# A change to a kernel

A Trainium2 kernel in raw Bass. Each change is traced through the code before it is run; then its result is given, and at the end why.

## The inputs

From the reference program:

~~~python
kernel_name = 'mk_gnn_preln_d4_gnn_r8_d888a6'
~~~

The reference program's inputs, by name, type and shape:

~~~text
x: float32 [6250, 256]
src: int32 [106250]
dst: int32 [106250]
edge_attr_64: float32 [106250, 64]
edge_weight: float32 [106250]
L0_gnn_fw1: float32 [256, 64]
L0_gnn_fb1: float32 [256]
L0_gnn_fw2: float32 [256, 256]
L0_gnn_fb2: float32 [256]
L0_gnn_w1: float32 [256, 256]
L0_gnn_w2: float32 [256, 256]
L0_gnn_b2: float32 [256]
L0_gnn_w3: float32 [256, 256]
L0_gnn_b3: float32 [256]
L1_gnn_W0: float32 [256, 256]
L1_gnn_att_src0: float32 [1, 8, 32]
L1_gnn_att_dst0: float32 [1, 8, 32]
L1_gnn_b0: float32 [256]
L1_gnn_W1: float32 [64, 256]
L1_gnn_att_src1: float32 [1, 1, 64]
L1_gnn_att_dst1: float32 [1, 1, 64]
L1_gnn_b1: float32 [64]
L2_gnn_W: float32 [256, 256]
L2_gnn_b: float32 [256]
L3_gnn_W1: float32 [256, 64]
L3_gnn_b1: float32 [64]
L3_gnn_g1: float32 [64]
L3_gnn_be1: float32 [64]
L3_gnn_W2: float32 [64, 2]
L3_gnn_b2: float32 [2]
L3_gnn_g2: float32 [2]
L3_gnn_be2: float32 [2]
L3_gnn_Wd: float32 [2, 256]
L3_gnn_bd: float32 [256]
~~~

## The kernel

This version passes the check below. Parts that the changes do not touch are left out, as marked.

~~~python
from contextlib import ExitStack, contextmanager
import concourse.bass as bass
from concourse import mybir
F32 = mybir.dt.float32
I32 = mybir.dt.int32
U32 = mybir.dt.uint32
U8 = mybir.dt.uint8
ALU = mybir.AluOpType
ACT = mybir.ActivationFunctionType
AX = mybir.AxisListType
P = 128
N = 6250
# ... lines 13 to 15 left out
PLANES = KH + 1
RING = 3
ROWS = 8
AHEAD = 4
TURN = 2 * RING
TILES = 832
GT = 4
GROUPS = TILES // GT
NB = 4
ITERS = GROUPS // NB
CT = 4
CN = CT * P
# ... lines 28 to 30 left out
PEEL = 5
PAD_DST = 6300
NW = NP
HEADS = 8
HID = D // HEADS
# ... lines 36 to 45 left out
SEG = GT * NB
# ... lines 47 to 78 left out
def hold(eng, ph, sem, value):
    eng.wait_ge(sem, value)
    eng.sem_inc(ph.seen, 1)
class Phase:
# ... lines 83 to 91 left out
    def sb(self, name, shape, dtype=F32):
        return self.stack.enter_context(self.nc.sbuf_tensor(f"{self.tag}_{name}", shape, dtype))
    def ps(self, name, cols, rows=P):
        return self.stack.enter_context(self.nc.psum_tensor(f"{self.tag}_{name}", [rows, cols], F32))
# ... lines 96 to 129 left out
    def __init__(self, base, turns=None):
# ... lines 131 to 145 left out
    def __init__(self, ph, shared, ring=2):
        self.ph, self.nc, self.shared, self.ring = ph, ph.nc, shared, ring
# ... lines 148 to 206 left out
def psum_pair(ph, name):
    ps = ph.ps(name, 2 * CT * D)
    return [ps[:, p * CT * D:(p + 1) * CT * D] for p in range(2)]
def wait_stored(eng, ph, stored, c, each=16):
# ... lines 211 to 231 left out
def constants(nc, dram, sh):
    with Phase(nc, "const") as ph:
# ... lines 234 to 239 left out
        with nc.Block() as block:
            @block.sync
            def _(sp):
                sp.dma_start(sh["src_sb"][:, :], dram["src_cols"][:, :]).then_inc(loaded, 16)
# ... lines 244 to 247 left out
            def _(pool):
                nc.gpsimd.iota(iota_i[:, :], [[1, P]], base=0, channel_multiplier=0)
                nc.gpsimd.iota(part_i[:, :], [[0, 1]], base=0, channel_multiplier=1).then_inc(made, 1)
# ... lines 251 to 261 left out
                nc.vector.tensor_copy(sh["iota"][:, :], iota_i[:, :])
                nc.vector.tensor_copy(sh["part"][:, :], part_i[:, :])
# ... lines 264 to 267 left out
                nc.vector.tensor_tensor(sh["rel"][:, :], sh["dst_sb"][:, :], base_b[:, :],
                                        ALU.subtract).then_inc(rel_done, 1)
                dve.wait_ge(rel_done, 2)
def embed0(nc, dram, sh, acc):
    with Phase(nc, "n0") as ph:
# ... lines 273 to 286 left out
        with nc.Block() as block:
# ... lines 288 to 311 left out
            def _(dve):
# ... lines 313 to 319 left out
                def step(at):
                    if at(0) and isinstance(at(0).n, int) and at(0).n == 3:
                        penalties()
                    if at(0):
# ... lines 324 to 326 left out
                        if isinstance(c.n, int) and 0 < c.n < PEEL:
                            part = NW // (PEEL - 1)
                            nc.vector.memset(acc[:, :, (c.n - 1) * part:c.n * part], 0.0).then_inc(cleared, 1)
# ... lines 330 to 355 left out
def gather_all(nc, pool, ph, sh, table, rows, idx, used, per, idx_done, gathered):
    def indices(it, q):
        nc.gpsimd.tensor_copy(idx[q][:, :], sh["src_sb"][:, bass.ds(it * SEG, SEG)]).then_inc(idx_done, 1)
    def tiles(it, q, more):
        hold(pool, ph, idx_done, it + 1)
        for b in range(NB):
            r = (q * NB + b) % len(rows)
            hold(pool, ph, used, (it * NB + b) * per + per)
            if b == NB - 1 and more:
                indices(it + 1, (q + 1) % len(idx))
            for t in range(GT):
                j = b * GT + t
                nc.gpsimd.indirect_dma_start(
                    out=rows[r][:, t, :], out_offset=None, in_=table[:, :],
                    in_offset=bass.IndirectOffsetOnAxis(ap=idx[q][:, j:j + 1].bitcast(U32), axis=0),
                ).then_inc(gathered[r], 16)
    turns = len(idx)
# ... lines 373 to 378 left out
def select_group(nc, sel, sh, g):
    col = sh["rel"][:, bass.ds(g * GT, GT)]
    return nc.vector.tensor_tensor(sel, sh["iota"][:, :].unsqueeze(1).to_broadcast([P, GT, P]),
                                   col.unsqueeze(2).to_broadcast([P, GT, P]), ALU.is_equal)
# ... lines 383 to 385 left out
class WindowBases:
    def __init__(self, eng, sh, tag, lag):
        self.eng, self.sh, self.lag, self.body = eng, sh, lag, None
# ... lines 389 to 397 left out
    def load(self, tile, n):
        self.eng.load(self.regs[:n], self.sh["dst_sb"][0:1, bass.ds(tile, n)])
# ... lines 400 to 402 left out
def skewed(eng, step, tail):
    for b in range(NB):
        step(0, b, True)
    with eng.Fori(1, ITERS) as it:
        for b in range(NB):
            step(it, b, False)
    tail(ITERS - 1)
def edges_schnet(nc, dram, sh, acc):
    with Phase(nc, "l0") as ph:
# ... lines 412 to 417 left out
        cut_i = ph.sb("cut_i", [P, TILES], I32)
# ... lines 419 to 421 left out
        idx = [ph.sb(f"idx{i}", [P, SEG], I32) for i in range(2)]
        sel = [ph.sb(f"sel{i}", [P, GT, P]) for i in range(NB)]
# ... lines 424 to 427 left out
        psz = ph.ps("psz", 2 * KH * 512)
        psw = ph.ps("psw", 1024)
        psa = ph.ps("psa", 1024)
        S = ph.sem
# ... lines 432 to 435 left out
        idx_done = S("idx_done")
# ... lines 437 to 440 left out
        w_done = S("w_done", 4)
        biased = S("biased")
        msg_done = S("msg_done", 2 * NB)
        sel_done = S("sel_done")
        win_done = S("win_done", 2 * NB)
        added = S("added", GT)
        ph.begin()
        with nc.Block() as block:
            @block.sync
            def _(sp):
# ... lines 451 to 456 left out
                def edges(it):
                    for q in range(2):
                        hold(sp, ph, z_done, it * NB + 2 * q + 1)
                        sp.dma_start(edge[q][:, :], dram["edge_t"][bass.ds(it * 2 + q, 1), :, :]
                                     .rearrange("a p n -> (a p) n")).then_inc(edge_in[q], 16)
                edges(0)
                for w in range(2):
                    sp.dma_start(dram["pen_h"].rearrange("(t h) w e -> t h w e", h=HEADS)[:, :, w, :],
                                 dram["pen"][w, :, :].unsqueeze(1).to_broadcast([TILES, HEADS, P])).then_inc(pen_out, 16)
                with sp.Fori(0, ITERS - 1) as it:
# ... lines 467 to 469 left out
            def _(pool):
                gather_all(nc, pool, ph, sh, dram["tab0"], rows, idx, msg_done, 2, idx_done, gathered)
            @block.scalar
            def _(act):
# ... lines 474 to 477 left out
                with act.Fori(0, ITERS) as it:
                    for b in range(NB):
# ... lines 480 to 493 left out
                        nc.scalar.activation(m[:, :, :], m[:, :, :], ACT.Exp, scale=-1.0).then_inc(exp_done, 1)
# ... lines 495 to 497 left out
            def _(dve):
# ... lines 499 to 515 left out
                def select(it, b, t):
                    g = it * NB + b
                    if t == 0:
                        dve.wait_ge(win_done, 2 * g + 2)
                    ins = nc.vector.tensor_scalar(sel[b][:, t, :], sh["iota"][:, :], sh["rel"][:, bass.ds(g * GT + t, 1)],
                                                  cut[:, bass.ds(g * GT + t, 1)], ALU.is_equal, ALU.mult)
                    if t == GT - 1:
                        ins.then_inc(sel_done, 1)
                def bias(it, b, h):
                    g = it * NB + b
                    dve.wait_ge(w_done, 2 * g + h + 5)
                    if h == 0:
                        dve.wait_ge(win_done, 2 * g + 6)
                    nc.vector.tensor_tensor(msg[b % 2][:, 2 * h:2 * h + 2, :],
                                            psw[:, h * 512:(h + 1) * 512].rearrange("p (t n) -> p t n", n=D),
                                            fb2[:, :].unsqueeze(1).to_broadcast([P, 2, D]), ALU.add).then_inc(biased, 1)
# ... lines 532 to 538 left out
                def add(it, b, bases, t):
                    g = it * NB + b
                    if t % 2 == 0:
                        dve.wait_ge(win_done, 2 * g + t // 2 + 2 * NB + 1)
                    dve.wait_ge(added, GT * g + t + GT)
                    a = acc[:, :, bass.ds(bases[t], P)]
                    nc.vector.tensor_tensor(a, a, psa[:, t * D:(t + 1) * D].rearrange("p (k r) -> p k r", k=KH),
                                            ALU.add).then_inc(added, 1)
                def softplus(it, b):
                    g = it * NB + b
                    dve.wait_ge(ln_done, g + 1)
                    dve.wait_ge(w_done, 2 * g + 2)
# ... lines 551 to 589 left out
            def _(pe):
# ... lines 591 to 606 left out
                def filters(it, b):
                    g = it * NB + b
                    pe.wait_ge(ssp_done, g + 3)
                    for h in range(2):
# ... lines 611 to 615 left out
                        last.then_inc(w_done, 1)
                def windows(it, b):
                    g = it * NB + b
                    pe.wait_ge(sel_done, g + 1)
                    for h in range(2):
                        pe.wait_ge(msg_done, 2 * g + h + 2 * NB + 1)
                        pe.wait_ge(added, GT * g + 2 * h + 2)
                        for t in (2 * h, 2 * h + 1):
                            for k in range(KH):
                                last = nc.tensor.matmul(psa[:, t * D + k * P:t * D + (k + 1) * P],
                                                        msg[b % 2][:, t, k * P:(k + 1) * P], sel[b][:, t, :],
                                                        start=True, stop=True)
                        last.then_inc(win_done, 1)
# ... lines 629 to 642 left out
def nodes_schnet(nc, dram, sh, acc):
    with Phase(nc, "n1") as ph:
# ... lines 645 to 655 left out
        S = ph.sem
# ... lines 657 to 670 left out
        with nc.Block() as block:
            @block.sync
            def _(sp):
# ... lines 674 to 681 left out
                for h in range(HEADS):
                    p = (h * HID) % P
                    for j, name in enumerate(("att_src", "att_dst")):
                        sp.dma_start(att[p:p + HID, h * HID // P, j * HEADS + h:j * HEADS + h + 1],
                                     dram[name][h * HID:(h + 1) * HID].rearrange("(p a) -> p a", a=1)).then_inc(w_in, 16)
                def step(at):
                    if at(0):
                        c = at(0)
                        hold(sp, ph, nm.norm_done, c.n + 1)
                        wait_stored(sp, ph, x_stored, c)
                        sp.dma_start(nm.X[c.p][:, :, :], node_rows(dram["x"], c.n)).then_inc(res_in[c.p], 16)
                    if at(1):
                        c = at(1)
                        hold(sp, ph, x_done, c.n + 1)
# ... lines 696 to 699 left out
            def _(pool):
                def step(at):
                    c = at(0)
                    hold(pool, ph, a_done, c.n + 3)
                    hold(pool, ph, o_done, c.n + 3)
# ... lines 705 to 710 left out
            def _(act):
                act.preload_act_table_set(EXP_LN)
                def step(at):
                    if at(3):
# ... lines 715 to 717 left out
                        att_ps = nm.psT[c.p][:, 0:CT * 2 * HEADS].rearrange("p (t n) -> p t n", n=2 * HEADS)
                        nc.scalar.activation(O[c.p][:, :, D:D + HEADS], att_ps[:, :, 0:HEADS], ACT.Copy)
                        wait_stored(act, ph, a_stored, c)
                        nc.scalar.activation(A[c.p][:, :, :], att_ps, ACT.Copy).then_inc(a_done, 1)
                    if at(2):
                        nm.deviations(act, at(2))
                    if at(0):
# ... lines 725 to 727 left out
                        for k in range(KH):
                            last = nc.scalar.activation(ssp[c.p][:, k, :], psO[c.p][:, k * CN:(k + 1) * CN], ACT.Exp,
# ... lines 730 to 739 left out
            def _(dve):
# ... lines 741 to 749 left out
                def softplus(c):
# ... lines 751 to 754 left out
                    for k in range(KH):
                        part = ssp[c.p][:, k, :]
                        last = nc.vector.scalar_tensor_tensor(out=part, in0=psO[c.p][:, k * CN:(k + 1) * CN],
                                                              scalar=b2[:, k:k + 1], in1=part, op0=ALU.add, op1=ALU.max)
                    last.then_inc(ssp_done, 1)
                def residual(c):
# ... lines 761 to 767 left out
                    nc.vector.tensor_tensor(nm.X[c.p][:, :, :], nm.X[c.p][:, :, :],
                                            b3[:, :].unsqueeze(1).to_broadcast([P, CT, D]), ALU.add).then_inc(x_done, 1)
                    dve.wait_ge(x_done, c.n + 1)
                    nm.statistics(dve, c)
                def table(c):
                    dve.wait_ge(mm_done, c.n + 3)
                    wait_stored(dve, ph, o_stored, c)
                    for k in range(2):
                        last = nc.vector.tensor_tensor(O[c.p][:, 2 * k:2 * k + 2, 0:D],
                                                       psO[c.p][:, k * 512:(k + 1) * 512].rearrange("p (t n) -> p t n", n=D),
                                                       gat_b[:, :].unsqueeze(1).to_broadcast([P, 2, D]), ALU.add)
# ... lines 779 to 790 left out
            def _(pe):
# ... lines 792 to 803 left out
                def hidden(c):
                    pe.wait_ge(y_added, c.n + 1)
                    for k in range(KH):
                        for f in range(KH):
                            last = nc.tensor.matmul(psO[c.p][:, k * CN:(k + 1) * CN], w2[:, f, k * P:(k + 1) * P],
                                                    acc[:, f, bass.ds(c.n * CN, CN)],
# ... lines 810 to 836 left out
def edges_gat(nc, dram, sh, acc):
    W2 = 2 * HEADS
    WC = W2 + 1
    DW = D + HEADS
    SH = SEG * HEADS
    with Phase(nc, "l1") as ph:
        next_c = ph.sb("next_c", [P, TILES], I32)
        is_last = ph.sb("is_last", [P, TILES])
# ... lines 845 to 851 stand in the diff
        sel_t = [ph.sb(f"sel_t{i}", [P, GT, P]) for i in range(2)]
        pen = [ph.sb(f"pen{i}", [P, 2, P]) for i in range(2)]
        scan, full, both = ph.sb("scan", [P, 2, P]), ph.sb("full", [P, 2, P]), ph.sb("both", [P, P])
        tile_of, head_of = ph.sb("tile_of", [P, SEG]), ph.sb("head_of", [P, HEADS])
        head_t = ph.sb("head_t", [HEADS, P])
        minus0 = ph.sb("minus0", [P, 1])
        ends = ph.sb("ends", [P, 2, SEG])
        chain = ph.sb("chain", [HEADS, 2, SEG + 2])
        lanes, into = ph.sb("lanes", [P, 2, SEG]), ph.sb("into", [P, 2])
        logit = ph.sb("logit", [P, 2, SH])
        lrelu = [ph.sb(f"lrelu{i}", [P, 2, SH]) for i in range(2)]
        diff = [ph.sb(f"diff{i}", [P, SH]) for i in range(2)]
        att = [ph.sb(f"att{i}", [P, SH]) for i in range(2)]
        src_v = [ph.sb(f"src_v{i}", [P, SH]) for i in range(2)]
# ... lines 866 to 873 stand in the diff
        S = ph.sem
        acc_zero = S("acc_zero")
        loaded, setup, link_p = S("loaded"), S("setup"), S("link_p")
# ... lines 877 to 883 stand in the diff
        att_done = S("att_done", 1)
        val_done = S("val_done", 2)
        scan_done, ends_done, ends_ps = S("scan_done"), S("ends_done"), S("ends_ps")
        first_done, carry_done, carry_ps = S("first_done"), S("carry_done", 1), S("carry_ps", 1)
        lane_done, into_done, full_done, both_done = S("lane_done", 1), S("into_done"), S("full_done"), S("both_done", 2)
        max_ps = S("max_ps", 1)
        sums_done, lrelu_done, logits = S("sums_done"), S("lrelu_done"), S("logits", 2)
        w_done = S("w_done")
# ... lines 892 to 894 left out
        win_done = S("win_done", RING * NB * GT)
        added = S("added", GT)
        one = sel[1][0:HEADS, :, :].rearrange("h t e -> h (t e)")[:, 0:TILES]
        by_edge = lambda w: w[:, 0:SEG * WC].rearrange("p (t n) -> p t n", n=WC)
        ph.begin()
        with nc.Block() as block:
            @block.sync
            def _(sp):
# ... lines 903 to 907 left out
                def windows_of(c, b):
                    g = c.n * NB + b
                    hold(sp, ph, exp_in, g + 1)
                    for t, base in enumerate(window_bases(sp, regs, sh, g)):
                        sp.dma_start(win[c.p * NB + b][:, t, :], dram["att_tab"][bass.ds(base, P), :]
                                     ).then_inc(win_in[c.p * NB + b], 16)
                def step(at):
                    c = at(0)
                    hold(sp, ph, both_done, c.n + 1)
                    sp.dma_start(pen[c.p][:, :, :], dram["pen_h"][bass.ds(c.n * SH, SH), :, :]).then_inc(pen_in[c.p], 16)
                    for b in range(NB):
                        windows_of(c, b)
# ... lines 920 to 947 stand in the diff
                for k in range(PLANES):
                    last = nc.scalar.activation(acc[:, k, :], sh["iota"][:, 0:1].to_broadcast([P, NW]), ACT.Copy)
                last.then_inc(acc_zero, 1)
                def copy_sel(c, b):
                    g = c.n * NB + b
# ... lines 953 to 955 left out
                                         ACT.Copy).then_inc(st_done, 1)
                def copy_att(c):
                    act.wait_ge(exp_in, c.n * NB + 3 * NB)
                    act.wait_ge(logits, c.n + 1)
                    nc.scalar.activation(att[c.p][:, :], att_ps, ACT.Copy).then_inc(att_done, 1)
# ... lines 961 to 967 stand in the diff
                                         scale=-1.0).then_inc(drop_done, 1)
                    act.wait_ge(drop_done, c.n + 1)
                    if not (isinstance(c.n, int) and c.n == 0):
                        act.wait_ge(scaled, c.n)
                    act.wait_ge(alpha_ps, c.n + 1)
                    nc.scalar.activation(alpha[:, :], drop[:, :], ACT.Exp, scale=-1.0).then_inc(alpha_done, 1)
# ... lines 974 to 992 left out
                in_turns(act, step, 1, ITERS)
            @block.vector
            def _(dve):
# ... lines 996 to 1000 left out
                nc.vector.tensor_copy(head_t[:, :].rearrange("h (t k) -> h t k", k=HEADS),
                                      sh["ident"][0:HEADS, 0:HEADS].unsqueeze(1).to_broadcast([HEADS, SEG, HEADS]))
                for k in range(KH):
                    per = HEADS // KH
                    nc.vector.tensor_copy(feat_t[:, k, :].rearrange("h (j n) -> h j n", n=HID),
                                          sh["ident"][0:HEADS, k * per:(k + 1) * per].unsqueeze(2).to_broadcast([HEADS, per, HID]))
# ... lines 1007 to 1009 left out
                for w in wx:
                    last = nc.vector.memset(w[:, :], 0.0)
                ch.link(last)
                for w in wx:
                    last = nc.vector.memset(by_edge(w)[:, :, W2:WC], 1.0)
# ... lines 1015 to 1018 left out
                dve.wait_ge(loaded, 16 * 5)
                penalty(one[:, :], row["first"][:, :], row["last"][:, :])
                penalty(pass_on[:, 0, :], row["first"][:, :], row["prev"][:, :])
                penalty(pass_on[:, 1, :], row["last"][:, :], row["next"][:, :])
                nc.vector.tensor_tensor(pass_on[:, 0, :], pass_on[:, 0, :], one[:, :], ALU.min)
                back = lambda a: a.rearrange("h (n t) -> h n t", t=SEG)
# ... lines 1025 to 1035 stand in the diff
                    dve.wait_ge(both_done, c.n + 2)
                    nc.vector.tensor_tensor_scan(scan[:, 0, :], pen[c.p][:, 0, :], val_ps, -BIG, ALU.add, ALU.max)
                    nc.vector.tensor_tensor_scan(scan[:, 1, ::-1], pen[c.p][:, 1, ::-1], val_ps[:, ::-1],
                                                 -BIG, ALU.add, ALU.max).then_inc(scan_done, 1)
                    dve.wait_ge(scan_done, c.n + 1)
                    at_ends = scan[:, :, :].rearrange("p w e -> p (w e)")[:, P - 1:P + 1]
                    nc.vector.tensor_tensor(ends[:, :, :], tile_of[:, :].unsqueeze(1).to_broadcast([P, 2, SEG]),
                                            at_ends.unsqueeze(2).to_broadcast([P, 2, SEG]), ALU.mult).then_inc(ends_done, 1)
                def carries(c):
# ... lines 1045 to 1047 left out
                    nc.vector.tensor_copy(chain[:, 0, 0:1], chain[:, 0, SEG:SEG + 1]).then_inc(first_done, 1)
                    dve.wait_ge(first_done, c.n + 1)
                    nc.vector.tensor_tensor_scan(chain[:, 0, 1:SEG + 1], pass_on[:, 0, bass.ds(c.n * SEG, SEG)],
                                                 psm[0:HEADS, ends_at:ends_at + SEG], chain[:, 0, 0:1], ALU.add, ALU.max)
                    nc.vector.tensor_tensor_scan(chain[:, 1, 0:SEG - 1][:, ::-1],
                                                 pass_back[:, bass.ds(c.n * SEG, SEG - 1)],
                                                 psm[0:HEADS, ends_at + SEG + 1:ends_at + 2 * SEG][:, ::-1],
                                                 -BIG, ALU.add, ALU.max).then_inc(carry_done, 1)
                def maxima(c):
                    dve.wait_ge(carry_ps, c.n + 2)
                    nc.vector.tensor_tensor(lanes[:, :, :], tile_of[:, :].unsqueeze(1).to_broadcast([P, 2, SEG]),
                                            psm[:, lanes_at:lanes_at + 2 * SEG].rearrange("p (w t) -> p w t", t=SEG),
# ... lines 1060 to 1063 left out
                    nc.vector.tensor_tensor_scan(full[:, 0, :], pen[c.p][:, 0, :], val_ps, into[:, 0:1], ALU.add, ALU.max)
                    nc.vector.tensor_tensor_scan(full[:, 1, ::-1], pen[c.p][:, 1, ::-1], val_ps[:, ::-1],
# ... lines 1066 to 1069 left out
                def logits_of(c):
# ... lines 1071 to 1074 left out
                    nc.vector.tensor_tensor(logit[:, 1, :], val_ps, att[c.p][:, :], ALU.add).then_inc(sums_done, 1)
                    nc.vector.tensor_tensor(by_edge(wx[c.p])[:, :, HEADS:W2], by_tile(val_ps),
                                            is_last[:, bass.ds(c.n * SEG, SEG)].unsqueeze(2).to_broadcast([P, SEG, HEADS]),
                                            ALU.mult)
                    dve.wait_ge(sums_done, c.n + 1)
                    dve.wait_ge(fall_ps, c.n + 1)
                    nc.vector.scalar_tensor_tensor(out=lrelu[c.p][:, :, :], in0=logit[:, :, :], scalar=0.2,
                                                   in1=logit[:, :, :], op0=ALU.mult, op1=ALU.max).then_inc(lrelu_done, 1)
                    dve.wait_ge(lrelu_done, c.n + 1)
# ... lines 1084 to 1094 stand in the diff
                    bases = window_bases(dve, regs, sh, g)
                    if rescale and isinstance(c.n, int) and c.n == 0:
                        dve.wait_ge(acc_zero, 1)
                    if rescale:
                        dve.wait_ge(alpha_ps, c.n + 2)
                        dve.wait_ge(added, GT * (g + 1))
                        a = acc[:, 0:KH, bass.ds(bases[0], 1)]
                        nc.vector.tensor_tensor(a, a, psm[:, spread_at:spread_at + KH].unsqueeze(2), ALU.mult)
                        a = acc[0:HEADS, KH, bass.ds(bases[0], 1)]
                        nc.vector.tensor_tensor(a, a, alpha[:, :], ALU.mult).then_inc(scaled, 1)
                        dve.wait_ge(scaled, c.n + 1)
                    for t in range(GT):
                        dve.wait_ge(win_done, (g + RING * NB) * GT + t + 1)
                        dve.wait_ge(added, (g + 1) * GT + t)
                        a = acc[:, :, bass.ds(bases[t], P)]
                        part = psa[:, t * 512:t * 512 + PLANES * P].rearrange("p (k c) -> p k c", c=P)
                        nc.vector.tensor_tensor(a, a, part, ALU.add).then_inc(added, 1)
                def step(at):
# ... lines 1113 to 1129 left out
                    if a:
                        add(a, 2)
                    if c:
                        select(c, 2)
                    if m:
# ... lines 1135 to 1140 stand in the diff
                        message(m, 0)
                        message(m, 1)
                in_turns(dve, step, 2, ITERS)
            @block.tensor
            def _(pe):
                pe.wait_ge(setup, 1)
                def values(c):
                    pe.wait_ge(src_done, c.n + 1)
                    pe.wait_ge(logits, c.n + 2)
                    nc.tensor.transpose(val_ps, src_v[c.p][:, :], sh["ident"][:, :]).then_inc(val_done, 1)
                def tile_ends(c):
# ... lines 1152 to 1155 left out
                    nc.tensor.matmul(psm[0:HEADS, ends_at:ends_at + 2 * SEG], head_of[:, :],
                                     ends[:, :, :].rearrange("p w t -> p (w t)"), start=True, stop=True).then_inc(ends_ps, 1)
                def carry_lanes(c):
                    pe.wait_ge(carry_done, c.n + 2)
                    pe.wait_ge(lane_done, c.n + 1)
                    nc.tensor.matmul(psm[:, lanes_at:lanes_at + 2 * SEG].rearrange("p (w t) -> p w t", t=SEG), head_t[:, :],
                                     chain[:, :, 0:SEG], start=True, stop=True).then_inc(carry_ps, 1)
                def edge_maxima(c):
                    pe.wait_ge(both_done, c.n + 3)
                    nc.tensor.transpose(val_ps, both[:, :], sh["ident"][:, :]).then_inc(max_ps, 1)
                def falls(c):
# ... lines 1167 to 1169 left out
                    out = psm[0:HEADS, fall_at:fall_at + 1]
                    nc.tensor.matmul(out, lrelu[1 - c.p][:, 1, (SEG - 1) * HEADS:SH], sh["ident"][:, P - 1:P],
                                     start=True, stop=False)
                    nc.tensor.matmul(out, lrelu[c.p][:, 1, 0:HEADS], minus0[:, :], start=False, stop=True).then_inc(fall_ps, 1)
                def spread(c):
# ... lines 1175 to 1177 left out
                    for k in range(KH):
                        last = nc.tensor.matmul(psm[:, spread_at + k:spread_at + k + 1], feat_t[:, k, :], alpha[:, :],
                                                start=True, stop=True)
                    last.then_inc(alpha_ps, 1)
                def transpose(c, b):
                    g = c.n * NB + b
                    pe.wait_ge(sel_done, g + 1)
                    pe.wait_ge(st_done, g + 1)
                    for t in range(GT):
                        last = nc.tensor.transpose(pst[:, t * P:(t + 1) * P], sel[c.p][:, b * GT + t, :], sh["ident"][:, :])
                    last.then_inc(st_ps, 1)
                def expand(c, b):
# ... lines 1190 to 1194 left out
                    for t in range(GT):
                        col = (b * GT + t) * HEADS
                        last = nc.tensor.matmul(att_ps[:, col:col + HEADS], sel_t[b % 2][:, t, :],
                                                win[c.p * NB + b][:, t, HEADS:W2], start=True, stop=True)
                    last.then_inc(exp_in, 1)
                def windows(c, b):
                    g = c.n * NB + b
                    pe.wait_ge(msg_done, g + 1)
                    for t in range(GT):
                        j = b * GT + t
                        pe.wait_ge(added, g * GT + t + 1)
                        for k in range(PLANES):
                            col = t * 512 + k * P
                            left = rows[c.r][:, j, k * P:(k + 1) * P] if k < KH else wx[c.p][:, j * WC:j * WC + P]
                            last = nc.tensor.matmul(psa[:, col:col + P], left, sel[c.p][:, j, :], start=True, stop=True)
                        last.then_inc(win_done, 1)
# ... lines 1211 to 1245 left out
                in_turns(pe, step, 2, ITERS)
def nodes_gat(nc, dram, sh, acc):
    W2 = 2 * HEADS
    DEEP = 3
    with Phase(nc, "n2") as ph:
# ... lines 1251 to 1256 left out
        agg = ph.sb("agg", [P, CT * HEADS, HID])
        stats, mv = pair_of(ph, "stats", [P, CT, 6]), pair_of(ph, "mv", [P, CT, 2])
        std, rstd, shift = (pair_of(ph, n, [P, CT]) for n in ("std", "rstd", "shift"))
        ps = ph.ps("psU", DEEP * CT * D)
        psU = [ps[:, r * CT * D:(r + 1) * CT * D] for r in range(DEEP)]
        psd = ph.ps("psd", 1024)
        dd_of = lambda n: psd[:, n % 2 * 512:n % 2 * 512 + CT * W2].rearrange("p (t n) -> p t n", n=W2)
        S = ph.sem
# ... lines 1265 to 1267 left out
        back_done, link_l, l_done, w_done = S("back_done"), S("link_l"), S("l_done"), S("w_done")
# ... lines 1269 to 1281 left out
        with nc.Block() as block:
# ... lines 1283 to 1314 left out
            def _(act):
                act.preload_act_table_set(EXP_LN)
                def weights(n):
                    act.wait_ge(l_done, n + 1)
                    after(act, h_done, n - 1)
                    nc.scalar.activation(both_w[n % 2][:, :, :, :], both_l[n % 2][:, :, :, :], ACT.Exp).then_inc(w_done, 1)
# ... lines 1321 to 1324 left out
                def exponential(n):
                    act.wait_ge(neg_done, n + 1)
                    nc.scalar.activation(neg[n % 2][:, :, :], neg[n % 2][:, :, :], ACT.Exp, scale=-1.0).then_inc(exp_done, 1)
                def deviations(n):
# ... lines 1329 to 1333 left out
                    nc.scalar.activation(rstd[n % 2][:, :], std[n % 2][:, :], ACT.Exp, scale=-0.5).then_inc(std_done, 1)
# ... lines 1335 to 1361 left out
            def _(dve):
                dve.wait_ge(w_in, 32)
                def logits(n):
# ... lines 1365 to 1373 left out
                    nc.vector.tensor_tensor(l[:, :, :, :], l[:, :, :, :],
                                            top[p][:, :, :].unsqueeze(1).to_broadcast([P, 2, CT, HEADS]),
                                            ALU.subtract).then_inc(l_done, 1)
                def shares(n):
                    ch = Chain(dve, link_w, n * 3)
                    w, d, dd = both_w[n % 2], den[n % 2], dd_of(n)
                    dve.wait_ge(w_done, n + 1)
# ... lines 1381 to 1384 left out
                    nc.vector.tensor_tensor(w[:, :, :, :], w[:, :, :, :],
                                            d[:, :, :].unsqueeze(1).to_broadcast([P, 2, CT, HEADS]),
                                            ALU.mult).then_inc(share_done, 1)
                def attention(n):
                    heads = H[n % 2][:, :, :].rearrange("p t (h n) -> p (t h) n", n=HID)
# ... lines 1390 to 1393 left out
                    nc.vector.tensor_tensor(heads, heads, of_head(0).unsqueeze(2).to_broadcast([P, CT * HEADS, HID]), ALU.mult)
                    per = HEADS * CT // 2
                    for k, (lo, hi) in enumerate(BANKS):
                        last = nc.vector.tensor_tensor(agg[:, k * per:(k + 1) * per, :],
                                                       psU[n % DEEP][:, lo:hi].rearrange("p (h n) -> p h n", n=HID),
                                                       of_head(1)[:, k * per:(k + 1) * per].unsqueeze(2)
                                                       .to_broadcast([P, per, HID]), ALU.mult)
# ... lines 1401 to 1421 left out
                def table(n):
                    dve.wait_ge(mm_done, n + 1)
                    for k, (lo, hi) in enumerate(BANKS):
                        last = nc.vector.tensor_tensor(O[n % 2][:, 2 * k:2 * k + 2, :],
                                                       psU[n % DEEP][:, lo:hi].rearrange("p (t n) -> p t n", n=D),
                                                       mean_b[:, :].unsqueeze(1).to_broadcast([P, 2, D]), ALU.add)
# ... lines 1428 to 1447 left out
            def _(pe):
                pe.wait_ge(w_in, 32)
                def sums(n):
# ... lines 1451 to 1453 left out
                    for t in range(CT):
                        for k in range(KH):
                            col = t * D + k * P
                            nc.tensor.transpose(out[:, col:col + P], acc[:, k, n * CN + t * P:n * CN + (t + 1) * P],
# ... lines 1458 to 1482 left out
def edges_rows(nc, dram, sh, tag, table, width, acc, deep, degree=None, split=None):
# ... lines 1484 to 1487 left out
    with Phase(nc, tag) as ph:
        rows = [ph.sb(f"rows{i}", [P, GT, width]) for i in range(ROWS)]
        idx = [ph.sb(f"idx{i}", [P, SEG], I32) for i in range(4)]
        sel = [ph.sb(f"sel{i}", [P, GT, P]) for i in range(ROWS)]
        if split:
            runs, low, high = (ph.sb(n, [P, TILES], I32) for n in ("runs", "low", "high"))
            low_b, high_b = ph.sb("low_b", [P, TILES], U8), ph.sb("high_b", [P, TILES], U8)
            runs_in, bytes_done, bytes_out = ph.sem("runs_in"), ph.sem("bytes_done"), ph.sem("bytes_out")
            dst_l, prev_l = ph.sb("dst_l", [P, QUADS, RUN], I32), ph.sb("prev_l", [P, QUADS, RUN], I32)
            first_r, prev_r, last_r = (ph.sb(n, [OC, QUADS * LANES], I32) for n in ("first_r", "prev_r", "last_r"))
# ... lines 1498 to 1504 left out
        psa = ph.ps("psa", deep * GT * wide)
        S = ph.sem
        gathered = [S(f"gathered{i}") for i in range(ROWS)]
        idx_done, sel_done = S("idx_done"), S("sel_done")
        win_done = S("win_done", ROWS)
# ... lines 1510 to 1512 left out
        with nc.Block() as block:
            if split:
                @block.sync
                def _(sp):
                    sp.dma_start(runs[:, :], dram["src_runs"][:, :]).then_inc(runs_in, 16)
                    for i, (name, part) in enumerate((("lo_row", low_b), ("hi_row", high_b))):
                        sp.wait_ge(bytes_done, i + 3)
                        sp.dma_start(dram[name].rearrange("a (p n) -> (a p) n", p=P), part[:, :]).then_inc(bytes_out, 16)
# ... lines 1521 to 1537 left out
            if degree:
# ... lines 1539 to 1544 left out
                def _(act):
                    for k in range(KH):
                        last = nc.scalar.activation(acc[:, k, :], sh["iota"][:, 0:1].to_broadcast([P, NW]), ACT.Copy)
# ... lines 1548 to 1555 left out
            def _(pool):
                gather_all(nc, pool, ph, sh, table, rows, idx, win_done, 1, idx_done, gathered)
            @block.vector
            def _(dve):
                regs = [dve.alloc_register(f"{tag}_base{t}") for t in range(GT)]
                def select(turn, b):
                    g = turn * ROWS + b
                    dve.wait_ge(win_done, g + 1)
                    select_group(nc, sel[b][:, :, :], sh, g).then_inc(sel_done, 1)
                def add(g, b):
                    bases = window_bases(dve, regs, sh, g)
                    dve.wait_ge(win_done, g + ROWS + 1)
                    for t in range(GT):
                        dve.wait_ge(added, GT * (g + deep) + t)
                        if width == D:
                            a = acc[:, :, bass.ds(bases[t], P)]
                            p = by_tile(b)[:, t, :].rearrange("p (k r) -> p k r", k=KH)
                        else:
                            a = acc[:, bass.ds(bases[t], P)]
# ... lines 1575 to 1588 left out
                def same_destination():
                    keep, one, cont = split
                    dve.wait_ge(dst_in, 16 * (2 * OC * NB * QUADS + 3 * OC))
                    nc.vector.tensor_tensor(keep[:, :, :], dst_l[:, :, :], prev_l[:, :, :], ALU.is_equal)
                    nc.vector.tensor_tensor(one[:, :], first_r[:, :], last_r[:, :], ALU.is_equal)
                    nc.vector.tensor_tensor(cont[:, :], first_r[:, :], prev_r[:, :], ALU.is_equal).then_inc(linked, 1)
# ... lines 1595 to 1597 left out
                def degrees():
                    ch = Chain(dve, cols_done)
                    nc.vector.tensor_scalar(upto[:, :], sh["iota"][:, :], sh["part"][:, 0:1], None, ALU.is_ge).then_inc(cols_in, 1)
# ... lines 1601 to 1632 left out
            def _(pe):
# ... lines 1634 to 1649 left out
                with pe.Fori(0, GROUPS // ROWS) as turn:
                    for b in range(ROWS):
                        g = turn * ROWS + b
                        pe.wait_ge(sel_done, g + 1)
# ... lines 1654 to 1659 left out
                        last.then_inc(win_done, 1)
def nodes_mean(nc, dram, sh, acc, dinv_r, acc3, inv, dinv_c):
    AHEAD = 3
    with Phase(nc, "n3") as ph:
# ... lines 1664 to 1668 left out
        S = ph.sem
# ... lines 1670 to 1675 left out
        with nc.Block() as block:
# ... lines 1677 to 1715 left out
            def _(dve):
# ... lines 1717 to 1726 left out
                def scaled(c):
                    dve.wait_ge(mm_done, c.n + 3)
                    wait_stored(dve, ph, o_stored, c)
                    col = bass.ds(c.n * CN, CN)
# ... lines 1731 to 1742 left out
            def _(pe):
                pe.wait_ge(w_in, 16)
                def unstage(c):
                    pe.wait_ge(staged, c.n + 1)
                    pe.wait_ge(o_done, c.n + 1)
                    for t in range(CT):
                        for k in range(KH):
                            col = t * D + k * P
# ... lines 1751 to 1783 left out
def nodes_gcn(nc, dram, sh, dinv, acc3, acc4):
    with Phase(nc, "n4") as ph:
# ... lines 1786 to 1790 left out
        ps = ph.ps("ps", 1024)
        HC = CN // 2
        S = ph.sem
# ... lines 1794 to 1798 left out
        with nc.Block() as block:
# ... lines 1800 to 1815 left out
            def _(dve):
# ... lines 1817 to 1820 left out
                with dve.Fori(0, CHUNKS) as c:
                    for h in range(2):
                        dve.wait_ge(mm_done, c * 2 + h + 3)
                        col = bass.ds(c * CN + h * HC, HC)
# ... lines 1825 to 1835 left out
def edges_pairs(nc, dram, sh, acc4, last_edge, has, dinv_c, keep, one, cont):
# ... lines 1837 to 1839 left out
    with Phase(nc, "l4") as ph:
# ... lines 1841 to 1866 left out
        S = ph.sem
# ... lines 1868 to 1881 left out
        with nc.Block() as block:
# ... lines 1883 to 1914 left out
            def _(pool):
                pool.wait_ge(stored, 16 * QUADS)
                for t in range(NT):
                    nc.gpsimd.indirect_dma_start(
                        out=node[:, t, :], out_offset=None, in_=dram["sums"][:, :],
                        in_offset=bass.IndirectOffsetOnAxis(ap=last_edge[:, t:t + 1].bitcast(U32), axis=0),
                    ).then_inc(fetched, 16)
            @block.scalar
            def _(act):
# ... lines 1924 to 1948 left out
                nc.scalar.activation(rstd[:, :], var[:, :], ACT.Exp, scale=-0.5).then_inc(std_done, 1)
# ... lines 1950 to 1954 left out
            def _(dve):
                ch = Chain(dve, link)
                nc.vector.tensor_scalar(minus[:, :], sh["part"][:, :], -1.0, None, ALU.mult).then_inc(setup, 1)
# ... lines 1958 to 1965 left out
                def one_hot(q, turn):
# ... lines 1967 to 1970 left out
                    nc.vector.tensor_scalar(hot[b][:, :], lo_b[q][:, b * RUN:(b + 1) * RUN], sh["part"][:, 0:1], None,
                                            ALU.is_equal).then_inc(hot_dve, 1)
                def mask(q, turn, b):
# ... lines 1974 to 1977 left out
                    nc.vector.scalar_tensor_tensor(out=own[q % 2 * NB + b][:, :], in0=hi_b[q][:, b * RUN:(b + 1) * RUN],
                                                   scalar=sh["pair"][:, 0:1], in1=psg[:, b * RUN:(b + 1) * RUN],
                                                   op0=ALU.is_equal, op1=ALU.mult).then_inc(masked, 1)
# ... lines 1981 to 1991 left out
                dve.wait_ge(reduced, ITERS + 2)
# ... lines 1993 to 1996 left out
                nc.vector.tensor_tensor(spread[:, :, :], at_run[:, :].unsqueeze(1).to_broadcast([P, QUADS, LANES]),
                                        scan[:, :, RUN - 1:RUN].to_broadcast([P, QUADS, LANES]), ALU.mult).then_inc(ends_done, 1)
# ... lines 1999 to 2019 left out
                ch.link(nc.vector.tensor_scalar(valid[:, full:full + 1, :], sh["part"][:, 0:1].unsqueeze(2).to_broadcast([P, 1, OC]),
                                                float(N % P), None, ALU.is_lt))
# ... lines 2022 to 2132 left out
        sh = {"ident": keep("ident", [P, P]), "iota": keep("iota", [P, P]), "ones": keep("ones", [P, P]),
              "eps": keep("eps", [P, 1]), "part": keep("part", [P, 1]), "pair": keep("pair", [P, 1]), "src_sb": keep("src_sb", [P, TILES], I32),
              "dst_sb": keep("dst_sb", [P, TILES], I32), "rel": keep("rel", [P, TILES])}
# ... lines 2136 to 2202 left out
~~~

## The check

Each version is built for the chip and then run in the instruction-level simulator with its race detector on. The run must end, and the outputs must be finite and agree with the reference within bounds. A version can fail by a data race, a semaphore race, a deadlock, NaN or inf, wrong values, a read of memory that it has not written, or a refusal by the build. The simulator fills memory that was never written with NaN and refuses most reads of bytes that still belong to an earlier tile.

## Change 1, to the kernel above

~~~diff
--- before.py
+++ after.py
@@ -845,7 +845,6 @@
         row = {n: ph.sb(f"row_{n}", [HEADS, TILES], I32) for n in ("first", "last", "prev", "next")}
         pass_on, pass_back = ph.sb("pass_on", [HEADS, 2, TILES]), ph.sb("pass_back", [HEADS, TILES])
         rows = [ph.sb(f"rows{i}", [P, SEG, DW]) for i in range(RING)]
-        idx = [ph.sb(f"idx{i}", [P, SEG], I32) for i in range(RING)]
         sel = [ph.sb(f"sel{i}", [P, SEG, P]) for i in range(2)]
         wx = [ph.sb(f"wx{i}", [P, SEG * WC + P - WC]) for i in range(2)]
         win = [ph.sb(f"win{i}", [P, GT, W2]) for i in range(2 * NB)]
@@ -866,8 +865,11 @@
         drop, alpha = ph.sb("drop", [HEADS, 1]), ph.sb("alpha", [HEADS, 1])
         feat_t = ph.sb("feat_t", [HEADS, KH, P])
         pst = ph.ps("pst", 512)
-        val_ps, att_ps = ph.ps("val_ps", 512)[:, 0:SH], ph.ps("att_ps", 512)[:, 0:SH]
+        att_ps = ph.ps("att_ps", 512)[:, 0:SH]
         psm = ph.ps("psm", 512)
+        val_ps = psm[:, 512 - SH:512]
+        fixed = ph.ps("fixed", 512)
+        iota_ps, w_ps = fixed[:, 0:P], fixed[:, P:P + SH]
         psa = ph.ps("psa", GT * 512)
         ends_at, lanes_at, fall_at = 0, 2 * SEG, 4 * SEG
         spread_at = fall_at + 1
@@ -877,7 +879,7 @@
         gathered = [S(f"gathered{i}") for i in range(RING * NB)]
         win_in = [S(f"win_in{i}") for i in range(2 * NB)]
         pen_in = [S(f"pen_in{i}") for i in range(2)]
-        idx_done, sel_done = S("idx_done"), S("sel_done")
+        iota_in, sel_done = S("iota_in"), S("sel_done")
         st_ps = S("st_ps", 1)
         st_done = S("st_done", 1)
         exp_in = S("exp_in", 2 * NB)
@@ -920,28 +922,17 @@
                 staggered(sp, step, 0, ITERS, 2)
             @block.gpsimd
             def _(pool):
-                def indices(n, q):
-                    nc.gpsimd.tensor_copy(idx[q][:, :], sh["src_sb"][:, bass.ds(n * SEG, SEG)]).then_inc(idx_done, 1)
-                def tiles(n, q, more):
-                    r = q % RING
-                    hold(pool, ph, idx_done, n + 1)
+                for n in range(ITERS):
+                    r = n % RING
                     for b in range(NB):
-                        hold(pool, ph, win_done, (n * NB + b + 1) * GT)
-                        if b == NB - 1 and more:
-                            hold(pool, ph, val_done, n + 1)
-                            indices(n + 1, (r + 1) % RING)
+                        pool.wait_ge(win_done, (n * NB + b + 1) * GT)
                         for t in range(GT):
                             j = b * GT + t
                             nc.gpsimd.indirect_dma_start(
                                 out=rows[r][:, j, :], out_offset=None, in_=dram["tab1"][:, :],
-                                in_offset=bass.IndirectOffsetOnAxis(ap=idx[r][:, j:j + 1].bitcast(U32), axis=0),
+                                in_offset=bass.IndirectOffsetOnAxis(ap=sh["src_sb"][:, n * SEG + j:n * SEG + j + 1].bitcast(U32),
+                                                                    axis=0),
                             ).then_inc(gathered[r * NB + b], 16)
-                indices(0, 0)
-                with pool.Fori(0, ITERS // TURN) as turns:
-                    for q in range(TURN):
-                        tiles(turns * TURN + q, q, True)
-                for n in range(ITERS - ITERS % TURN, ITERS):
-                    tiles(n, n % TURN, n < ITERS - 1)
             @block.scalar
             def _(act):
                 act.preload_act_table_set(EXP_LN)
@@ -961,7 +952,8 @@
                 def weights(c):
                     act.wait_ge(logits, c.n + 3)
                     nc.scalar.activation(by_edge(wx[c.p])[:, :, 0:HEADS], diff[c.p][:, :].rearrange("p (t h) -> p t h", h=HEADS),
-                                         ACT.Exp).then_inc(w_done, 1)
+                                         ACT.Exp)
+                    nc.scalar.activation(w_ps, diff[c.p][:, :], ACT.Exp).then_inc(w_done, 1)
                 def shrink(c):
                     act.wait_ge(fall_ps, c.n + 2)
                     nc.scalar.activation(drop[:, :], psm[0:HEADS, fall_at:fall_at + 1], ACT.Relu,
@@ -1025,11 +1017,15 @@
                 nc.vector.tensor_tensor(back(pass_back[:, :])[:, :, ::-1], back(pass_on[:, 1, :]), back(one[:, :]),
                                         ALU.min).then_inc(setup, 1)
                 nc.vector.tensor_tensor(is_last[:, :], sh["dst_sb"][:, :], next_c[:, :], ALU.not_equal).then_inc(setup, 1)
+                nc.vector.tensor_copy(iota_ps, sh["iota"][:, :]).then_inc(iota_in, 1)
+                dve.wait_ge(iota_in, 1)
                 dve.wait_ge(setup, 4)
                 def select(c, b):
                     g = c.n * NB + b
                     dve.wait_ge(win_done, (g + 1) * GT + (RING - 2) * NB * GT)
-                    select_group(nc, sel[c.p][:, b * GT:(b + 1) * GT, :], sh, g).then_inc(sel_done, 1)
+                    col = sh["rel"][:, bass.ds(g * GT, GT)]
+                    nc.vector.tensor_tensor(sel[c.p][:, b * GT:(b + 1) * GT, :], iota_ps.unsqueeze(1).to_broadcast([P, GT, P]),
+                                            col.unsqueeze(2).to_broadcast([P, GT, P]), ALU.is_equal).then_inc(sel_done, 1)
                 def tile_maxima(c):
                     dve.wait_ge(val_done, c.n + 3)
                     dve.wait_ge(pen_in[c.p], c.k * 16 + 16)
@@ -1084,11 +1080,10 @@
                     nc.vector.tensor_tensor(diff[c.p][:, :], lrelu[c.p][:, 0, :], lrelu[c.p][:, 1, :],
                                             ALU.subtract).then_inc(logits, 1)
                 def message(c, b):
-                    if b == 0:
-                        dve.wait_ge(w_done, c.n + 1)
                     part = slice(b * GT, (b + 1) * GT)
                     m = rows[c.r][:, part, 0:D].rearrange("p t (h n) -> p t h n", n=HID)
-                    nc.vector.tensor_tensor(m, m, by_edge(wx[c.p])[:, part, 0:HEADS].unsqueeze(3).to_broadcast([P, GT, HEADS, HID]),
+                    w = w_ps.rearrange("p (t h) -> p t h", h=HEADS)[:, part, :]
+                    nc.vector.tensor_tensor(m, m, w.unsqueeze(3).to_broadcast([P, GT, HEADS, HID]),
                                             ALU.mult).then_inc(msg_done, 1)
                 def add(c, b, rescale=False):
                     g = c.n * NB + b
@@ -1135,6 +1130,8 @@
                         logits_of(m)
                     if a:
                         add(a, 3)
+                    if m:
+                        dve.wait_ge(w_done, m.n + 1)
                     if c:
                         select(c, 3)
                     if m:
~~~

### Trace

1. Hunks in order.
 - The `idx` ring is removed from l1.
 - `val_ps` moves from its own bank to `psm[:, 512 - SH:512]`. A new bank `fixed` holds `iota_ps` and `w_ps`.
 - Semaphore `idx_done` gives way to `iota_in`.
 - The pool stream becomes a static loop of 52 trips. Offsets come straight from `sh["src_sb"]`, and `pool.wait_ge` replaces `hold`.
 - `weights` gains a second ACT Exp into `w_ps`.
 - DVE setup copies the iota into `iota_ps`, and `select` reads it there.
 - `message` reads `w_ps` and loses its `w_done` wait.
 - The DVE step gains `dve.wait_ge(w_done, m.n + 1)` before `select(c, 3)`.

2. Space. SEG = 16, HEADS = 8 and SH = 128. PSUM before was pst 1, val 1, att 1, psm 1, psa 4, which is 8 banks. After it is pst 1, att 1, psm 1, fixed 1, psa 4, again 8. SBUF shrinks by three [P,16] int tiles. `fixed` uses columns 0..127 and 128..255. In `psm`, ends take 0..31, lanes 32..63, fall 64, spread from 65, and `val_ps` takes 384..511. No columns overlap.

3. Operand rules. The Trainium skill's PSUM page allows a VectorE instruction only one tensor input from PSUM. `select` has `iota_ps` in PSUM and `rel` in SBUF. `message` has `m` in SBUF and `w` in PSUM. The scans have `pen` in SBUF and `val_ps` in PSUM. The logit sum has `val_ps` and `att` in SBUF. `w_ps` and `iota_ps` are fp32, so the 4-byte write rule is met. Each case has one PSUM tensor input.

4. Gather. The static slice `sh["src_sb"][:, n*16+j:n*16+j+1]` ends at column 51·16+16 = 832 = TILES, so it is in bounds. The bytes are written in `constants` and already read by pool in l0. The old copy only moved the same values, so the indices are identical. The `[P,1]` bitcast form is the one `last_edge[:, t:t + 1]` uses.

5. Removed waits: `idx_done`, and `val_done >= n+1` before `indices`. The latter protected an idx slot whose gathers had to be finished. Does it also protect `rows`? The remaining wait at n=0, b=0 is win_done ≥ 4, against an initial 48. At n=3, b=0 it is 52, meaning group 0 windows are complete. At n=51, b=3 it is 832, meaning group 195, slot 48%3 = 0, the same slot as 51%3. Windows follow `msg_done`, whose message follows `logits_of`, which reads `src_v`. All readers of the old row are therefore before the overwrite, and the `gathered` increments of n+3 follow the use of n.

6. `hold` also increments `ph.seen`; its definition shows wait then increment. Does anything need pool's share? The lines of `Phase` are left out. In `edges_pairs`, pool issues gathers after a plain `pool.wait_ge(stored, 16 * QUADS)`, so a plain wait in static code occurs in this kernel.

7. Bank `fixed`: ACT writes `w_ps` while DVE could read `iota_ps` in the same bank and quadrants, which would be a collision. ACT starts after `act.wait_ge(logits, c.n + 3)`. With logits starting at 2 that means logits(c) is complete. For m=0 the value is 3. `select(c, 2)` and earlier selects precede that increment in DVE's order, and `diff` follows a wait on `lrelu_done` of a later instruction. After it DVE runs `add(a, 3)`, which touches psa and acc, then `w_done >= m.n+1`, then `select(c, 3)`. No DVE access of `fixed` lies in the window. In the prologue without m there are no weights; in the tail without c the wait still stands before `message`. The next weights need the next logits, behind both messages. The line that closes this is the new `w_done` wait.

8. Does `w_done` cover both activations? The increment sits on the second, and ScalarE is strict FIFO. The semaphore fires after the second has finished and the first was issued ahead of it, so PE's later use of `wx` through `msg_done` sees the same chain as before. The two activations write different memories.

9. Setup: `iota_ps` is written by DVE, then `dve.wait_ge(iota_in, 1)` closes the same-engine read-after-write. No other engine writes `fixed` before the first logits.

10. Can the earlier wait deadlock? DVE now needs weights(m) before select(c,3). `weights(m)` needs only logits(m), already issued. If ACT's step ran `copy_sel(c, 3)` before `weights(m)`, ACT would wait on st_ps, PE on sel_done, and DVE on w_done: a cycle. ACT's order is in the omitted lines 974 to 992. The printed lines do not show such an order. This stays open.

11. `psm` now carries more traffic. PE writes values, ends, lanes, maxima, fall and spread; DVE reads val, ends, lanes and spread; ACT reads fall.
 - tile_maxima(c): val_done, scans, then `ends_done` before tile_ends.
 - carries: `carry_done` precedes carry_lanes.
 - maxima: the full scans read `val_ps`; `both_done` precedes edge_maxima.
 - logits_of: the `val_ps` reads precede `lrelu_done`, whose data falls(c) consumes. values(c+1) waits for logits(c).
 This chain alternates strictly, so each PE write has its DVE reads behind it.

12. values(c+1) waits only on src_done and logits(c), and logits(c) alone does not order it after shrink(c). If PE issues spread(c) first, alpha_done orders shrink before it. The rescale read is safe if it stands on DVE after tile_maxima and before tile_ends is released, or if the src_v copy behind src_done follows it. The PE step (1211 to 1245), the DVE step's start (1113 to 1129), the waits of spread and tile_ends, and the producer of src_done are omitted. The printed lines neither close this nor exhibit an overlap.

13. Accumulation bits: falls uses start=True then start=False in adjacent PE instructions, so a transpose to `val_ps` cannot fall between them. All other groups in the bank are single matmuls.

14. Weighing. Space, operands, indices and the `fixed` bank hold. The riskiest new access is PE's `val_ps` transpose in the bank of fall and spread. Its main chain is closed by the waits of step 11, and logits(c) before values(c+1). The residue is a possible bank race at shrink or rescale, ahead of a possible cycle in ACT's order. Neither is established by a printed line, so the forecast is a narrow pass.

Verdict before the run: it passes the check (chance of passing: 56 in 100).

### Result

The version passed the check. It also gave the right result on a Trainium2 chip.

## Why change 1 passed

A near version failed with a data race:

~~~text
PsumBankConflict: PSUM bank conflict (core 0): PE WRITE(l1_psm) and the earlier DVE READ(l1_psm) both use PSUM bank 3, partitions 0-31, and nothing orders them: the earlier instruction is DVE instruction #3176 and engine PE is only synchronized with DVE instructions through #3175.
Prior Instruction I-7856 : DVE TensorTensor wait:S[l1_win_done]>=36 out=[dt.float32@l1_sel1_set:[[2048, 128], [1, 512]]] in=[dt.float32@l1_psm_set+128:[[512, 128], [0, 4], [1, 128]], dt.float32@rel_set+16:[[832, 128], [1, 4], [0, 128]]] op=AluOpType.is_equal  update:S[l1_sel_done]++1
[cut]
~~~

From that version to this one:

~~~diff
--- before.py
+++ after.py
@@ -866,7 +866,9 @@
         feat_t = ph.sb("feat_t", [HEADS, KH, P])
         pst = ph.ps("pst", 512)
-        val_ps, att_ps = ph.ps("val_ps", 512)[:, 0:SH], ph.ps("att_ps", 512)[:, 0:SH]
+        att_ps = ph.ps("att_ps", 512)[:, 0:SH]
         psm = ph.ps("psm", 512)
-        iota_ps, w_ps = psm[:, P:2 * P], [psm[:, (2 + i) * P:(3 + i) * P] for i in range(2)]
+        val_ps = psm[:, 512 - SH:512]
+        fixed = ph.ps("fixed", 512)
+        iota_ps, w_ps = fixed[:, 0:P], fixed[:, P:P + SH]
         psa = ph.ps("psa", GT * 512)
         ends_at, lanes_at, fall_at = 0, 2 * SEG, 4 * SEG
@@ -952,5 +954,5 @@
                     nc.scalar.activation(by_edge(wx[c.p])[:, :, 0:HEADS], diff[c.p][:, :].rearrange("p (t h) -> p t h", h=HEADS),
                                          ACT.Exp)
-                    nc.scalar.activation(w_ps[c.p], diff[c.p][:, :], ACT.Exp).then_inc(w_done, 1)
+                    nc.scalar.activation(w_ps, diff[c.p][:, :], ACT.Exp).then_inc(w_done, 1)
                 def shrink(c):
                     act.wait_ge(fall_ps, c.n + 2)
@@ -1079,9 +1081,7 @@
                                             ALU.subtract).then_inc(logits, 1)
                 def message(c, b):
-                    if b == 0:
-                        dve.wait_ge(w_done, c.n + 1)
                     part = slice(b * GT, (b + 1) * GT)
                     m = rows[c.r][:, part, 0:D].rearrange("p t (h n) -> p t h n", n=HID)
-                    w = w_ps[c.p].rearrange("p (t h) -> p t h", h=HEADS)[:, part, :]
+                    w = w_ps.rearrange("p (t h) -> p t h", h=HEADS)[:, part, :]
                     nc.vector.tensor_tensor(m, m, w.unsqueeze(3).to_broadcast([P, GT, HEADS, HID]),
                                             ALU.mult).then_inc(msg_done, 1)
@@ -1131,4 +1131,6 @@
                     if a:
                         add(a, 3)
+                    if m:
+                        dve.wait_ge(w_done, m.n + 1)
                     if c:
                         select(c, 3)
~~~

The easiest place to break is the bank holding the iota, because every `select` reads it on DVE. In this version `fixed = ph.ps("fixed", 512)` gives `iota_ps` and `w_ps` a bank that no printed PE instruction writes. Only ACT shares it, through `nc.scalar.activation(w_ps, diff[c.p][:, :], ACT.Exp)`. That write waits on `act.wait_ge(logits, c.n + 3)`, and after `logits_of(m)` DVE runs only `add(a, 3)` before `dve.wait_ge(w_done, m.n + 1)`, which stands ahead of `select(c, 3)`.

The near version had `iota_ps` at `psm[:, P:2 * P]`, in the bank PE writes. Its message names the pair. The DVE read is the `is_equal` of `select`, with `l1_win_done` >= 36, so g = 4: (4 + 1)·4 + 16. The PE write to `l1_psm` was synchronized only through #3175, and the read is #3176. Which PE write it was is not printed. Different columns do not help: the message says one bank and partitions 0-31, and the Trainium skill's PSUM page states the same bank × quadrant rule, reads included. The new wait's own failure, had it been left at `message`, is not run. `val_ps` could move into `psm`, but the waits for that are partly left out.

The trace in hindsight. Step 7 decided it: bank `fixed` has no PE writer and the moved wait keeps ACT's write away from `select(c, 3)`.

Step 7 has one false count, "behind both messages": NB = 4, so four messages per chunk read `w_ps`. Messages 0 and 1 are printed after the wait; 2 and 3 stand in left-out lines, so their order before the next `logits_of` is not shown.

Step 11 rests partly on the left-out waits of `falls`, `tile_ends` and `maxima`. Steps 10 and 12 rest on left-out step orders. The pass settles step 10's cycle, which does not occur, and step 12's overlaps as far as the checker sees. The chip run gave the right result too.

To carry over. When a constant operand moves into PSUM, list every other engine that reads or writes any column of that bank, and check that each such access is ordered against every read of the constant; disjoint columns do not count.
